# A change to a kernel

A Trainium2 kernel in raw Bass. Each change is traced through the code before it is run; then its result is given, and at the end why.

## The inputs

From the reference program:

~~~python
kernel_name = 'mk_xattn_ffn_d4_seqx_r4_a17d77'
~~~

The reference program's inputs, by name, type and shape:

~~~text
x: float32 [8, 256, 256]
ctx_1024: float32 [8, 77, 256]
fside_SxS2_0: float32 [256, 77]
L0_xattn_Wq: float32 [16, 256, 16]
L0_xattn_bq: float32 [16, 16]
L0_xattn_Wk: float32 [16, 256, 16]
L0_xattn_bk: float32 [16, 16]
L0_xattn_Wv: float32 [16, 256, 16]
L0_xattn_bv: float32 [16, 16]
L0_xattn_Wo: float32 [256, 256]
L0_xattn_bo: float32 [256]
L0_ffn_w1: float32 [1024, 256]
L0_ffn_conv_w: float32 [1024, 1, 3]
L0_ffn_conv_b: float32 [1024]
L0_ffn_w2: float32 [256, 1024]
L1_xattn_Wq: float32 [256, 256]
L1_xattn_Wk: float32 [256, 256]
L1_xattn_Wv: float32 [256, 256]
L1_xattn_Wp: float32 [256, 256]
L1_xattn_bp: float32 [256]
L1_xattn_ln_g: float32 [16]
L1_xattn_ln_b: float32 [16]
L1_ffn_in_proj_w: float32 [768, 256]
L1_ffn_in_proj_b: float32 [768]
L1_ffn_out_w: float32 [256, 256]
L1_ffn_out_b: float32 [256]
L1_ffn_gate_w: float32 [8, 256]
L1_ffn_gate_b: float32 [8]
L1_ffn_w1: float32 [8, 1024, 256]
L1_ffn_b1: float32 [8, 1024]
L1_ffn_w2: float32 [8, 256, 1024]
L1_ffn_b2: float32 [8, 256]
L1_ffn_ln1_g: float32 [256]
L1_ffn_ln1_b: float32 [256]
L1_ffn_ln2_g: float32 [256]
L1_ffn_ln2_b: float32 [256]
L2_xattn_Wq: float32 [256, 256]
L2_xattn_Wkv: float32 [256, 512]
L2_xattn_Wo: float32 [256, 256]
L2_xattn_rel_bias: float32 [32, 16]
L2_ffn_signatures_raw: float32 [64, 256]
L2_ffn_knot_values: float32 [8]
L2_ffn_temperature: float32 [1]
L2_ffn_compress_w1: float32 [256, 64]
L2_ffn_compress_b1: float32 [64]
L2_ffn_compress_w2: float32 [64, 2]
L2_ffn_compress_b2: float32 [2]
L2_ffn_spline_w1: float32 [64, 2, 16]
L2_ffn_spline_b1: float32 [64, 16]
L2_ffn_spline_w2: float32 [64, 16, 1]
L2_ffn_spline_b2: float32 [64, 1]
L2_ffn_directions: float32 [64, 256]
L2_ffn_norm_gamma: float32 [256]
L2_ffn_norm_beta: float32 [256]
L2_ffn_output_scale: float32 [1]
L3_ffn_weight: float32 [256, 256]
~~~

## The kernel

This version passes the check below. Parts that the changes do not touch are left out, as marked.

~~~python
# ... lines 1 to 3 stand in the diff
from concourse import mybir
F32 = mybir.dt.float32
BF16 = mybir.dt.bfloat16
U32 = mybir.dt.uint32
ALU = mybir.AluOpType
ACT = mybir.ActivationFunctionType
AX = mybir.AxisListType
P = 128
B = 8
S = 256
T = S // P
NT = B * T
D = 256
C = D // P
S2 = 77
H = 16
DH = D // H
# ... lines 21 to 23 left out
FC = FF // P
E = 8
G = 128
NTILES = 64
NCL = 8
TPC = NTILES // NCL
GRID = 16
COMP = 64
KNOTS = 8
BUCKETS = 32
NREL = S + S2 - 1
TABLE = 3 * GRID + GRID + 1 + D
EPS = 1e-5
ROUND = 1.5 * 2.0 ** 23
NORMS = ("ffn0", "norm2", "spline", "ctx3", "ffn3")
STAGES = ("att0", "ffn0", "att1", "qkv", "samp", "moe", "norm2", "att2", "route", "gates", "tail")
def relative_bucket(rel):
    half = BUCKETS // 2
# ... lines 42 to 51 left out
PACK1 = dict(before=P, in_w=C * 3 * D, in_b=3 * D, out_w=C * D, out_b=D, gate_w=C * E, gate_b=E, eb1=E * FC, eb2=D,
             ln1g=D, ln1b=D, ln2g=D, ln2b=D, onehot=NREL, rel=H)
PACK2 = dict(wq2=C * D, wk2=C * D, wv2=C * D, wo2=C * D,
             sig=D, knots=KNOTS, temp=1, oscale=1, cw1=C * COMP, cb1=1, cw2=2, cb2=2, table=TABLE,
             ng=D, nb=D, had=C * D, w3=C * D)
# ... lines 57 to 62 left out
        self.eng, self.sem, self.base, self.reg, self.per, self.n = eng, sem, 0, None, 0, 0
    def begin(self, reg, per):
        self.reg, self.per, self.n = reg, per, 0
# ... lines 66 to 69 left out
    def inc(self, ins):
        ins.then_inc(self.sem, 1)
        self.n += 1
        if self.reg is None:
            self.base += 1
            self.n = 0
    def sync(self):
        value = self.base + self.n
        if self.reg is not None:
            value = self.reg * self.per + value
        self.eng.wait_ge(self.sem, value)
    def link(self, ins):
        self.inc(ins)
        self.sync()
def program(nc, pack0, pack1, pack2, x_in, ctx_in, ctxT_in, w1T_in, w2T_in, ew1_in, ew2_in, out):
    with ExitStack() as ctx:
        def sb(name, shape, dt=F32):
            return ctx.enter_context(nc.sbuf_tensor(name, shape, dt))
        def sem(name):
            return ctx.enter_context(nc.semaphore(name))
        def sems(stage, *names):
            return {"stage": stage, **{n: sem(f"{stage}_{n}") for n in names}}
        X = sb("X", [P, NT, D])
        CTX = sb("CTX", [S2, B, D])
        CTXT = sb("CTXT", [P, C, B, S2])
        W0 = sb("W0", [P, N0])
        W1 = sb("W1", [P, N1])
# ... lines 97 to 99 left out
        identb = sb("identb", [P, P], BF16)
        neghalf = sb("neghalf", [P, NT * H])
        PS = ctx.enter_context(nc.psum_tensor("PS", [P, 8, 512], F32))
        assert N2 + KEEP0 <= N0, (N2 + KEEP0, N0)
        w = {}
        for tensor, pack, at in ((W0, PACK0, 0), (W1, PACK1, 0), (W0, PACK2, KEEP0)):
# ... lines 106 to 108 left out
        ident, ones, blk, iota = w["ident"], w["ones"], w["blk"], w["iota"]
        def kc(name, n):
            return w[name].rearrange("p (c n) -> p c n", c=C)
        def bank(b, n=512, at=0, parts=P):
            return PS[0:parts, b, at:at + n]
        class Cut:
            def __init__(self, tensor, at=0, end=None):
                self.t, self.at, self.end = tensor, at, end
            def __call__(self, n, parts=P, dt=F32):
                words = n if dt != BF16 else n // 2
                v = self.t[0:parts, self.at:self.at + words]
                self.at += words
                assert self.end is None or self.at <= self.end, (self.at, self.end)
                assert self.at <= self.t.shape[1], self.at
                return v.bitcast(BF16) if dt == BF16 else v
        small = sb("small", [P, 1024])
        csmall = Cut(small)
        stats = csmall(T * 6).rearrange("p (t s) -> p t s", t=T)
# ... lines 127 to 139 left out
        var_ready, rstd_ready, z_ready = (sem(n) for n in ("var_ready", "rstd_ready", "z_ready"))
        def nth(s, i):
            return i + B * NORMS.index(s["stage"])
        def ln_dve(ch, v, i, s, z, src=None):
# ... lines 144 to 172 left out
        CHUNKS = [min(P * c, HS - P) for c in range(NCH)]
# ... lines 174 to 184 left out
        QROWS = 32
# ... lines 186 to 210 left out
        cut = Cut(big, C * FF + FC * D, F_END)
# ... lines 212 to 274 left out
        def att_dve(v, ch, lay):
            s = at_
            def stats_of(j):
                b = j % 2
                if j >= 2:
                    v.wait_ge(s["z_ready"], SAMPLE(lay, j) - 1)
                for t in range(T):
                    ch.inc(v.bn_stats(a_stats[b][:, t, :], X[:, T * j + t, :]))
                ch.sync()
                for t in range(T):
                    ch.inc(v.bn_aggr(a_mv[b][:, t, :], a_stats[b][:, t, :]))
                ch.sync()
                v.tensor_scalar(a_ve[b], a_mv[b][:, :, 1], EPS, None, ALU.add).then_inc(s["var_ready"], 1)
# ... lines 288 to 319 left out
            def normed(u):
                o3 = bank(6 + u % 2, H * (DH + 1)).rearrange("p (h d) -> p h d", h=H)
                v.wait_ge(s["o_full"], PTILE(lay, u) + 1)
                if u:
                    v.wait_ge(s["on_ready"], PTILE(lay, u))
                ch.link(v.reciprocal(a_rec, o3[:, :, DH]))
                v.tensor_tensor(a_O.rearrange("p (h d) -> p h d", h=H), o3[:, :, 0:DH],
                                a_rec.unsqueeze(2).broadcast_to([P, H, DH]), ALU.mult).then_inc(s["on_ready"], 1)
# ... lines 328 to 332 left out
            def centered():
                v.wait_ge(in_ffn, 48)
                for name, wsum in zip(("wk1", "wq1"), a_wsum):
                    w3 = w[name].rearrange("p (g d) -> p g d", d=DH)
# ... lines 337 to 356 left out
            def keys_kept():
                for n in range(4):
                    m, half = n // 2, n % 2
                    v.wait_ge(s["k_psum"], 4 * lay + n + 1)
                    for w2 in range(2):
                        dst = a_KB[lay][:, m, w2, 4 * half:4 * half + 4, :].rearrange("p b s -> p (b s)")
                        src = bank(n, 4 * S2)
# ... lines 364 to 392 left out
            for u in range(NT + 1):
                i, odd = divmod(u, 2)
                if u >= 1:
                    normed(u - 1)
                if lay == 1 and odd and i + 2 < B:
                    head_normed(i + 2)
                if lay == 1 and not odd and i + 2 < B:
                    query_vars(i + 2)
                if u + 2 < NT:
                    scores(u + 2)
                if u >= 1:
# ... lines 404 to 409 stand in the diff
                        z_of(j)
                    else:
                        stats_of(j)
        def key_vars(v, ch, n):
            s = at_
            v.wait_ge(s["ksq_ready"], n + 1)
            ch.link(v.tensor_reduce(a_kvar[:, n * 2 * H:(n + 1) * 2 * H],
                                    a_ksq[:, n * 2 * D:(n + 1) * 2 * D].rearrange("p (g d) -> p g d", d=DH), AX.X, ALU.add))
# ... lines 418 to 429 left out
        def att_pool(g, lay):
# ... lines 431 to 434 left out
            def biased(j):
                bias = w["bo0" if lay == 0 else "bp1"].unsqueeze(1).broadcast_to([P, T, D])
                g.wait_ge(s["z_ready"], SAMPLE(lay, j) + 1)
                xs = X[:, T * j:T * j + T, :]
                g.tensor_tensor(xs, xs, bias, ALU.add).then_inc(s["xb_ready"], 1)
            def rstd_of(j):
                g.wait_ge(s["var_ready"], SAMPLE(lay, j) + 1)
                g.tensor_tensor(a_rstd[j % 2], a_ve[j % 2], neghalf[:, 0:T], ALU.pow).then_inc(s["rstd_ready"], 1)
# ... lines 443 to 490 left out
        def att_act(a, lay):
            s = at_
            scale = {0: DH ** -0.5, 1: 1.0, 2: 1.0}[lay]
            def taken(*key):
                a.wait_ge(s["ring_full"], ring[(lay,) + key] + 1)
            def extra(kind, j):
# ... lines 497 to 500 left out
                elif kind == "kt":
                    for m in range(C):
                        for w2 in range(2):
                            ins = a.activation(a_KB[lay][:, m, w2, j, :], bank(b, S2, m * S2), ACT.Identity,
                                               bias=a_bpar[:, w2:w2 + 1], scale=a_gpar[:, w2:w2 + 1])
# ... lines 506 to 672 left out
            def turned(u):
                pe.wait_ge(s["on_ready"], PTILE(lay, u) + 1)
                for c in range(C):
                    ins = pe.transpose(bank(6 + u % 2, P, c * P), a_O[:, c * P:(c + 1) * P], ident)
                ins.then_inc(s["ot_full"], 1)
# ... lines 678 to 724 left out
        cut = Cut(big)
# ... lines 726 to 731 left out
        cut = Cut(scr)
# ... lines 733 to 755 left out
        ffn0 = sems("ffn0", "wsum_ready", "wsum_psum", "taps_ready", "w_ready", "wide1_ready", "zT_psum", "zT_ready", "h_psum", "g_ready", "y_psum", "silu_ready", "amax_ready", "amaxT_psum",
                    "wide2_ready", "row2_psum", "row2_ready", "scaled_ready", "aq_ready", "o_psum", "o_kept")
        def ternary(ch, v, src, dst, inv):
            ch.link(v.tensor_scalar(src, src, inv, ROUND, ALU.mult, ALU.add))
            ch.link(v.tensor_scalar(src, src, ROUND, 1.0, ALU.subtract, ALU.min))
            ch.link(v.tensor_scalar(dst, src, -1.0, None, ALU.max))
# ... lines 762 to 764 left out
            def stats_of(i):
                b = i % 2
                for t in range(T):
                    ch.inc(v.bn_stats(f_stats[b][:, t, :], X[:, T * i + t, :]))
                ch.sync()
                for t in range(T):
                    ch.inc(v.bn_aggr(f_mv[b][:, t, :], f_stats[b][:, t, :]))
                ch.sync()
                v.tensor_scalar(f_ve[b], f_mv[b][:, :, 1], EPS, None, ALU.add).then_inc(var_ready, 1)
# ... lines 774 to 785 left out
                v.tensor_copy(f_wide1, f_deq.unsqueeze(2).broadcast_to([P, T, P])).then_inc(s["wide1_ready"], 1)
# ... lines 787 to 802 left out
                v.tensor_tensor(f_amax, f_top[:, 0, :], f_top[:, 1, :], ALU.max).then_inc(s["amax_ready"], 1)
# ... lines 804 to 842 left out
            v.sem_inc(s["w_ready"], 1)
# ... lines 844 to 865 left out
            def rstd_of(i):
                g.wait_ge(var_ready, i + 1)
                g.tensor_tensor(f_rstd[i % 2], f_ve[i % 2], neghalf[:, 0:T], ALU.pow).then_inc(rstd_ready, 1)
# ... lines 869 to 899 left out
            def normed(i):
                a.wait_ge(s["zT_psum"], i + 1)
                if i:
                    a.wait_ge(s["g_ready"], PAIRS * i)
                a.activation(f_row1, bank(4, S, S), ACT.Copy)
                a.activation(f_zT, bank(4).bitcast(BF16)[:, 0:C * S].rearrange("p (c s) -> p c s", c=C),
                             ACT.Copy).then_inc(s["zT_ready"], 1)
# ... lines 907 to 1024 left out
        cut = Cut(big)
# ... lines 1026 to 1029 left out
        cut = Cut(scr, FF * C + FC * D)
# ... lines 1031 to 1035 left out
        two = lambda view: [view() for _ in range(2)]
        cut = Cut(scr)
# ... lines 1038 to 1060 left out
        SLOT = sb("SLOT", [P, NT * 2], U32)
        SHARE = sb("SHARE", [P, NT, 2])
# ... lines 1063 to 1076 left out
        cut = Cut(scr, 8192)
# ... lines 1078 to 1087 left out
        qkv = sems("qkv", "var_ready", "rstd_ready", "z_ready", "zT_psum", "zT_ready", "qkv_psum", "q_evac", "v_evac", "z_kept", "bias_psum", "bias_ready")
# ... lines 1089 to 1097 left out
        def tiles(i, t=0, n=1):
# ... lines 1099 to 1117 left out
            v.tensor_scalar(q_rstd, q_mv[:, :, 1], EPS, None, ALU.add).then_inc(s["var_ready"], 1)
# ... lines 1119 to 1141 left out
            g.tensor_tensor(q_rstd, q_rstd, neghalf[:, 0:NT], ALU.pow).then_inc(s["rstd_ready"], 1)
# ... lines 1143 to 1150 left out
            a.sem_inc(s["zT_ready"], 2)
# ... lines 1152 to 1172 left out
            pe.sem_inc(s["zT_psum"], 2)
# ... lines 1174 to 1275 left out
                v.tensor_scalar(s_ve[u % 2], s_mv[u % 2][:, 1:2], EPS, None, ALU.add).then_inc(s["var_ready"], 1)
# ... lines 1277 to 1280 left out
            def normed(u):
                v.wait_ge(s["rstd_ready"], u + 1)
                v.wait_ge(s["y_taken"], turns(TAKES, u + 1))
                v.scalar_tensor_tensor(out=m_X1[:, tile_of(u), :], in0=s_yg[u % 2], scalar=s_rstd[u % 2], in1=w["ln1b"],
                                       op0=ALU.mult, op1=ALU.add).then_inc(s["x1_ready"], 1)
# ... lines 1286 to 1406 left out
            def rstd_of(u):
                g.wait_ge(s["var_ready"], u + 1)
                g.tensor_tensor(s_rstd[u % 2], s_ve[u % 2], neghalf[:, 0:1], ALU.pow).then_inc(s["rstd_ready"], 1)
# ... lines 1410 to 1485 left out
            def turned(u):
                pe.wait_ge(s["x1_ready"], u + 1)
                if u:
                    pe.wait_ge(s["xT_ready"], u)
                for c in range(C):
                    ins = pe.transpose(bank(7, P, c * P), m_X1[:, tile_of(u), c * P:(c + 1) * P], ident)
                ins.then_inc(s["xT_psum"], 1)
# ... lines 1493 to 1725 left out
            def rstd_of(i):
                g.wait_ge(var_ready, nth(s, i) + 1)
                g.tensor_tensor(n_rstd[i % 2], n_ve[i % 2], neghalf[:, 0:T], ALU.pow).then_inc(rstd_ready, 1)
# ... lines 1729 to 1771 left out
        cut = Cut(big)
        r_Z = cut(NT * D).rearrange("p (n d) -> p n d", n=NT)
        g_v, g_low, g_val, g_dif = (cut(NT * NCL) for _ in range(4))
        g_in, g_at = (cut(NT * NCL * (KNOTS - 1)).rearrange("p (n k) -> p n k", k=KNOTS - 1) for _ in range(2))
        r_OH = cut(NT * NTILES).rearrange("p (n c l) -> p n c l", n=NT, c=NCL)
        r_pick = cut(NT * NTILES)
        r_comp = cut(NT * 2).rearrange("p (n j) -> p n j", n=NT)
# ... lines 1779 to 1781 left out
        cut = Cut(scr)
# ... lines 1783 to 1791 left out
        r_h = [cut(S, parts=COMP) for _ in range(2)]
# ... lines 1793 to 1797 left out
        def route_dve(v, ch):
# ... lines 1799 to 1811 left out
            def stats_of(i):
                for t in range(T):
                    ch.inc(v.bn_stats(r_stats[i % 2][:, t, :], X[:, T * i + t, :]))
                ch.sync()
                for t in range(T):
                    ch.inc(v.bn_aggr(r_mv[i % 2][:, t, :], r_stats[i % 2][:, t, :]))
                ch.sync()
                v.tensor_scalar(r_ve[i % 2], r_mv[i % 2][:, :, 1], EPS, None, ALU.add).then_inc(s["var_ready"], 1)
            stats_of(0)
            stats_of(1)
            for i in range(B):
                v.wait_ge(s["rstd_ready"], i + 1)
# ... lines 1824 to 1832 left out
            v.tensor_tensor(r_comp, bank(3, NT * 2).rearrange("p (n j) -> p n j", n=NT), cb2, ALU.add).then_inc(s["cp_ready"], 1)
        def route_pool(g):
            s = route
            for i in range(B):
                g.wait_ge(s["var_ready"], i + 1)
                g.tensor_tensor(r_rstd[i % 2], r_ve[i % 2], neghalf[:, 0:T], ALU.pow).then_inc(s["rstd_ready"], 1)
        def route_act(a):
            s = route
            for i in range(B):
                a.wait_ge(s["zT_psum"], i + 1)
                a.activation(r_zT[i % 2], bank(0).rearrange("p (c n) -> p c n", c=C), ACT.Copy).then_inc(s["zT_ready"], 1)
                a.wait_ge(s["h_psum"], i + 1)
                a.activation(r_h[i % 2], bank(1 + i % 2, S, 0, COMP), ACT.Gelu, bias=w["cb1"][0:COMP, :]).then_inc(s["h_ready"], 1)
            a.wait_ge(s["cp_ready"], 1)
            a.activation(r_comp, r_comp, ACT.Tanh)
        def route_pe(pe):
            s = route
            cw1 = kc("cw1", COMP)
            pe.wait_ge(s["sig_ready"], 1)
            for c in range(C):
                ins = pe.transpose(bank(0, NTILES, c * NTILES), r_q[:, c * P:(c + 1) * P], ident[0:NTILES, 0:NTILES])
            ins.then_inc(s["sig_psum"], 1)
            pe.wait_ge(s["sigT_ready"], 1)
            def compressed(i):
                pe.wait_ge(s["h_ready"], i + 1)
                for t in range(T):
                    ins = pe.matmul(bank(3, 2, 2 * (T * i + t)), r_h[i % 2][:, t * P:(t + 1) * P], w["cw2"][0:COMP, :], start=True, stop=True)
                return ins
            for i in range(B):
                pe.wait_ge(s["z_kept"], i + 1)
                if i:
                    pe.wait_ge(s["zT_ready"], i)
                for t in range(T):
                    for c in range(C):
                        ins = pe.transpose(bank(0, P, c * S + t * P), r_Z[:, T * i + t, c * P:(c + 1) * P], ident)
                ins.then_inc(s["zT_psum"], 1)
                if i:
                    compressed(i - 1)
                pe.wait_ge(s["zT_ready"], i + 1)
                for k in range(C):
                    ins = pe.matmul(bank(1 + i % 2, S, 0, COMP), cw1[:, k, :], r_zT[i % 2][:, k, :], start=(k == 0), stop=(k == C - 1))
                ins.then_inc(s["h_psum"], 1)
# ... lines 1875 to 1880 left out
        def gates_dve(v, ch):
# ... lines 1882 to 1888 left out
            def calibrated(scores, turn):
                args = g_v.rearrange("p (b t c) -> p b t c", b=4, t=4) if turn == 0 else g_v.rearrange("p (n c) -> p n c", n=NT)
                v.tensor_scalar(args, scores, r_temp, -87.0, ALU.mult, ALU.max).then_inc(s["arg_ready"], 1)
                v.wait_ge(s["exp_ready"], turn + 1)
# ... lines 1893 to 1923 left out
            ch.link(v.tensor_reduce(r_sel, pick.rearrange("p n c l -> p n l c"), AX.X, ALU.add))
            first_max(calibrated(r_sel, 1), r_ohl)
            ch.link(v.tensor_tensor(r_OH, r_ohc.unsqueeze(3).broadcast_to([P, NT, NCL, TPC]),
                                    r_ohl.unsqueeze(2).broadcast_to([P, NT, NCL, TPC]), ALU.mult))
        def gates_pool(g):
            pass
        def gates_act(a):
            s = gates
# ... lines 1932 to 1949 stand in the diff
        f3_z = cut(T * D).rearrange("p (t d) -> p t d", t=T)
        f3_zT = cut(C * S).rearrange("p (c s) -> p c s", c=C)
# ... lines 1952 to 2221 stand in the diff
                sp.dma_start(out[i, :, :].rearrange("(t p) d -> p t d", p=P),
                             X[:, T * i:T * i + T, :]).then_inc(out_stored, 16)
            sp.wait_ge(out_stored, 16 * B)
        block = ctx.enter_context(nc.Block())
        @block.sync
        def _(sp):
            sp.dma_start(CTXT[:, :, :, :], ctxT_in.rearrange("(c p) b s -> p c b s", p=P)).then_inc(in_ctx, 16)
# ... lines 2229 to 2234 left out
            sp.dma_start(W1[:, :], pack1).then_inc(in_w2, 16)
# ... lines 2236 to 2241 left out
            sp.dma_start(CTX[:, :, :], ctx_in.rearrange("b s d -> s b d")).then_inc(in_ctx, 16)
# ... lines 2243 to 2380 left out
        ident=np.eye(P, dtype=np.float32), ones=np.ones((P, P), np.float32),
# ... lines 2382 to 2392 left out
        before=np.triu(np.ones((P, P), np.float32), 1),
        in_w=_rows(a["L1_ffn_in_proj_w"].T), in_b=_row(a["L1_ffn_in_proj_b"]),
        out_w=_rows(a["L1_ffn_out_w"].T), out_b=_row(a["L1_ffn_out_b"]),
# ... lines 2396 to 2408 left out
        oscale=_all(a["L2_ffn_output_scale"]), cw1=_rows(a["L2_ffn_compress_w1"]),
        cb1=_pad(a["L2_ffn_compress_b1"][:, None]), cw2=_pad(a["L2_ffn_compress_w2"]), cb2=_all(a["L2_ffn_compress_b2"]),
        table=np.concatenate([spline, spline], 0), ng=_all(a["L2_ffn_norm_gamma"]), nb=_all(a["L2_ffn_norm_beta"]),
# ... lines 2412 to 2420 left out
    for name, array in arrays.items():
        sent[name] = np.ascontiguousarray(array)
        args.append(nc.dram_tensor(name, array.shape, F32, kind="ExternalInput").ap())
# ... lines 2424 to 2427 left out
~~~

## The check

Each version is built for the chip and then run in the instruction-level simulator with its race detector on. The run must end, and the outputs must be finite and agree with the reference within bounds. A version can fail by a data race, a semaphore race, a deadlock, NaN or inf, wrong values, a read of memory that it has not written, or a refusal by the build. The simulator fills memory that was never written with NaN and refuses most reads of bytes that still belong to an earlier tile.

## Change 1, to the kernel above

~~~diff
--- before.py
+++ after.py
@@ -1,3 +1,4 @@
+import itertools
 from contextlib import ExitStack
 import numpy as np
 import concourse.bass as bass
@@ -404,6 +405,8 @@
                     residual(u - 1)
                 if lay == 0 and u == 5:
                     centered()
+                if lay == 2 and u in (12, 13):
+                    last_weights_dve(v, ch, u - 12)
                 j = i + AHEAD[lay] + 1
                 if j < B:
                     if odd:
@@ -1932,18 +1935,19 @@
             for turn in range(2):
                 a.wait_ge(s["arg_ready"], turn + 1)
                 a.activation(g_v, g_v, ACT.Exp, scale=-1.0).then_inc(s["exp_ready"], 1)
+                if turn == 0:
+                    last_weights_act(a)
         def gates_pe(pe):
-            pass
+            last_weights_pe(pe)
         cut = Cut(scr)
-        b_hh, b_h2 = (cut(T * GRID).rearrange("p (t g) -> p t g", t=T) for _ in range(2))
-        b_mag = cut(T)
+        b_hh, b_h2 = (cut(NT * GRID).rearrange("p (n g) -> p n g", n=NT) for _ in range(2))
+        b_mag = cut(NT)
+        b_oT, b_osT = (cut(B * P).rearrange("p (i n) -> p i n", i=B) for _ in range(2))
         b_y = cut(T * D).rearrange("p (t d) -> p t d", t=T)
-        b_xb = [cut(T * D).rearrange("p (t d) -> p t d", t=T) for _ in range(2)]
-        b_ohT = cut(P)
         b_ln = {}
         for kind in "scf":
             b_ln[kind] = (cut(T * 6).rearrange("p (t s) -> p t s", t=T), cut(T * 2).rearrange("p (t s) -> p t s", t=T),
-                          cut(T), cut(T))
+                          cut(T), cut(T), cut(T), cut(T))
         c_z = cut(T * D).rearrange("p (t d) -> p t d", t=T)
         c_zT = cut(C * S).rearrange("p (c s) -> p c s", c=C)
         c_aT = cut(S, parts=S2)
@@ -1952,270 +1956,313 @@
         h_q = cut(T * D).rearrange("p (t d) -> p t d", t=T)
         h_qb = cut(T * D, dt=BF16).rearrange("p (t d) -> p t d", t=T)
         h_qT = cut(C * S, dt=BF16).rearrange("p (c s) -> p c s", c=C)
+        h_y = [cut(T * D).rearrange("p (t d) -> p t d", t=T) for _ in range(2)]
+        cut = Cut(W1, P + PACK1["in_w"] + PACK1["in_b"] + PACK1["out_w"])
         h_n = cut(C * D).rearrange("p (c n) -> p c n", c=C)
         h_lt = cut(C * D).rearrange("p (c n) -> p c n", c=C)
         h_wb = cut(C * D, dt=BF16).rearrange("p (c n) -> p c n", c=C)
         h_w3T = cut(C * D, dt=BF16).rearrange("p (c n) -> p c n", c=C)
-        h_wide = cut(C * P).rearrange("p (c n) -> p c n", c=C)
+        h_wide = h_lt[:, :, 0:P]
         h_row = cut(D)
-        h_y = cut(T * D).rearrange("p (t d) -> p t d", t=T)
         h_wsc = csmall(C)
         h_winv = csmall(C)
         h_am = csmall(T)
-        h_sc = csmall(T)
+        h_sc = [csmall(T) for _ in range(2)]
         h_inv = csmall(T)
-        tail = sems("tail", "var_ready", "rstd_ready", "cz_ready",
-                    "fz_ready", "xb_ready", "par_psum", "par_used", "turn_psum", "turn_ready", "h_psum", "h_ready",
-                    "yc_psum", "yc_used", "w_ready", "wT_ready", "rot_psum", "q_ready", "qT_psum", "qT_ready",
+        h_round = csmall(2)
+        tail = sems("tail", "var_ready", "rstd_ready", "cz_ready", "fz_ready", "xb_ready", "par_psum", "o_psum", "o_ready",
+                    "h_psum", "h_ready", "yc_psum", "x2_ready", "w_ready", "wT_ready", "rot_psum", "q_ready", "qT_psum", "qT_ready",
                     "y3_psum", "x_ready")
+        for name, past in (("os_ready", "wide1_ready"), ("y_psum", "zT_psum"), ("y_used", "zT_ready"), ("x1_ready", "amax_ready"),
+                           ("c_psum", "amaxT_psum"), ("c_ready", "wide2_ready"), ("f_psum", "row2_psum"), ("f_ready", "row2_ready"),
+                           ("am_ready", "o_psum"), ("y3_used", "o_kept")):
+            tail[name] = ffn0[past]
+        PAST = ("os_ready", "y_psum", "y_used", "x1_ready", "c_psum", "c_ready", "f_psum", "f_ready", "am_ready", "y3_used")
+        def at(name, n):
+            return tail[name], n + (B if name in PAST else 0)
         def tail_norms():
-            for k in range(B + 1):
-                if k < B:
-                    yield ("s", k)
-                if k >= 1:
-                    yield ("f", k - 1)
-                if k < B:
-                    yield ("c", k)
-        b_norm = {key: n for n, key in enumerate(tail_norms())}
-        def tail_turns():
-            yield ("o", 0)
-            for k in range(B + 1):
-                if k + 1 < B:
-                    yield ("o", k + 1)
-                if k >= 1:
-                    yield ("f", k - 1)
-                if k < B:
-                    yield ("c", k)
-        b_turn = {key: n for n, key in enumerate(tail_turns())}
+            yield ("s", 0)
+            for j in range(B + 1):
+                if j < B:
+                    yield ("c", j)
+                if j >= 1:
+                    yield ("f", j - 1)
+                if j + 1 < B:
+                    yield ("s", j + 1)
+        b_var = {key: n + 1 for n, key in enumerate(tail_norms())}
+        b_rstd = {key: sum(1 if kind == "s" else 2 for kind, _ in itertools.islice(tail_norms(), n + 1))
+                  for n, key in enumerate(tail_norms())}
+        def rows(i):
+            return X[:, T * i:T * i + T, :]
+        def last_weights_dve(v, ch, part):
+            w3 = kc("w3", D)
+            if part == 0:
+                ch.inc(v.memset(h_round[:, 0:1], ROUND))
+                ch.inc(v.memset(h_round[:, 1:2], -ROUND))
+                ch.link(v.tensor_reduce(h_wsc, w3, AX.X, ALU.add, apply_absolute_value=True))
+                ch.link(v.tensor_scalar(h_wsc, h_wsc, 1.0 / D, 1e-5, ALU.mult, ALU.max))
+                ch.link(v.reciprocal(h_winv, h_wsc))
+                ch.link(v.tensor_tensor(h_n, w3, h_winv.unsqueeze(2).broadcast_to([P, C, D]), ALU.mult))
+                return
+            ch.inc(v.tensor_scalar(h_lt, h_n, -0.5, None, ALU.is_lt))
+            ch.link(v.tensor_scalar(h_n, h_n, 0.5, None, ALU.is_gt))
+            ch.link(v.tensor_tensor(h_wb, h_n, h_lt, ALU.subtract))
+            v.tensor_copy(h_wide, h_wsc.unsqueeze(2).broadcast_to([P, C, P])).then_inc(tail["w_ready"], 1)
+        def last_weights_pe(pe):
+            pe.wait_ge(tail["w_ready"], 1)
+            for o in range(C):
+                for c in range(C):
+                    pe.transpose(bank(0).bitcast(BF16)[:, c * D + o * P:c * D + (o + 1) * P],
+                                 h_wb[:, o, c * P:(c + 1) * P], identb[:, :])
+                ins = pe.transpose(bank(1, P, o * P), h_wide[:, o, :], ident)
+            ins.then_inc(qkv["bias_psum"], 1)
+        def last_weights_act(a):
+            a.wait_ge(qkv["bias_psum"], 2)
+            a.activation(h_w3T, bank(0).bitcast(BF16)[:, 0:C * D].rearrange("p (c n) -> p c n", c=C), ACT.Copy)
+            a.activation(h_row, bank(1, D), ACT.Copy).then_inc(tail["wT_ready"], 1)
         def tail_dve(v, ch):
             s = tail
-            w3 = kc("w3", D)
-            def stats_of(kind, i, src):
-                stats, mv_, ve_, rstd_ = b_ln[kind]
+            def magnitudes():
+                par = PS[:, 4:8, 0:4 * (4 * GRID + 1)].rearrange("p b (t k) -> p b t k", t=4)
+                by_bank = lambda m: m.rearrange("p (b t) g -> p b t g", b=4)
+                wide = [P, 4, 4, GRID]
+                comp, hh, h2 = by_bank(r_comp), by_bank(b_hh), by_bank(b_h2)
+                mag = b_mag.rearrange("p (b t) -> p b t", b=4)
+                v.wait_ge(s["par_psum"], 1)
+                ch.inc(v.tensor_tensor(hh, par[:, :, :, 0:GRID], comp[:, :, :, 0:1].broadcast_to(wide), ALU.mult))
+                ch.link(v.tensor_tensor(h2, par[:, :, :, GRID:2 * GRID], comp[:, :, :, 1:2].broadcast_to(wide), ALU.mult))
+                ch.link(v.tensor_tensor(b_hh, b_hh, b_h2, ALU.add))
+                ch.link(v.tensor_tensor(hh, par[:, :, :, 2 * GRID:3 * GRID], hh, ALU.add))
+                ch.link(v.tensor_scalar(b_hh, b_hh, 0.0, None, ALU.max))
+                ch.link(v.tensor_tensor(hh, par[:, :, :, 3 * GRID:4 * GRID], hh, ALU.mult))
+                ch.link(v.tensor_reduce(b_mag, b_hh, AX.X, ALU.add))
+                ch.link(v.tensor_tensor(mag, par[:, :, :, 4 * GRID], mag, ALU.add))
+                ch.link(v.tensor_scalar(b_mag, b_mag, w["oscale"], None, ALU.mult))
+                flat = r_OH.rearrange("p n c l -> p n (c l)")
+                for n in range(2):
+                    half = slice(n * NT // 2, (n + 1) * NT // 2)
+                    v.tensor_tensor(flat[:, half, :], flat[:, half, :], b_mag[:, half].unsqueeze(2).broadcast_to([P, NT // 2, NTILES]),
+                                    ALU.mult).then_inc(s["os_ready"], 1)
+            def stats_of(kind, src):
+                stats, mv_, ve_, rstd_, nm_, nmr_ = b_ln[kind]
                 for t in range(T):
                     ch.inc(v.bn_stats(stats[:, t, :], src(t)))
                 ch.sync()
                 for t in range(T):
                     ch.inc(v.bn_aggr(mv_[:, t, :], stats[:, t, :]))
                 ch.sync()
+                if kind != "s":
+                    v.tensor_scalar(nm_, mv_[:, :, 0], -1.0, None, ALU.mult)
                 v.tensor_scalar(ve_, mv_[:, :, 1], EPS, None, ALU.add).then_inc(s["var_ready"], 1)
-            def normed(kind, i, z):
-                stats, mv_, ve_, rstd_ = b_ln[kind]
-                v.wait_ge(s["rstd_ready"], b_norm[kind, i] + 1)
-                for t in range(T):
-                    ins = v.tensor_scalar(z[:, t, :], X[:, T * i + t, :], mv_[:, t, 0:1], rstd_[:, t:t + 1], ALU.subtract, ALU.mult)
-                ins.then_inc(s[kind + "z_ready"], 1)
             def curve(i):
-                par = PS[:, 0:2, 0:TABLE]
-                comp = r_comp[:, T * i:T * i + T, :]
-                wide = [P, T, GRID]
-                v.wait_ge(s["par_psum"], i + 1)
-                ch.inc(v.tensor_tensor(b_hh, par[:, :, 0:GRID], comp[:, :, 0:1].broadcast_to(wide), ALU.mult))
-                ch.link(v.tensor_tensor(b_h2, par[:, :, GRID:2 * GRID], comp[:, :, 1:2].broadcast_to(wide), ALU.mult))
-                ch.link(v.tensor_tensor(b_hh, b_hh, b_h2, ALU.add))
-                ch.link(v.tensor_tensor(b_hh, par[:, :, 2 * GRID:3 * GRID], b_hh, ALU.add))
-                ch.link(v.scalar_tensor_tensor(out=b_hh, in0=b_hh, scalar=0.0, in1=par[:, :, 3 * GRID:4 * GRID],
-                                               op0=ALU.max, op1=ALU.mult))
-                ch.link(v.tensor_reduce(b_mag, b_hh, AX.X, ALU.add))
-                ch.link(v.tensor_tensor(b_mag, par[:, :, 4 * GRID], b_mag, ALU.add))
-                ch.link(v.tensor_scalar(b_mag, b_mag, w["oscale"], None, ALU.mult))
-                for t in range(T):
-                    ins = v.scalar_tensor_tensor(out=b_y[:, t, :], in0=par[:, t, 4 * GRID + 1:TABLE], scalar=b_mag[:, t:t + 1],
-                                                 in1=r_Z[:, T * i + t, :], op0=ALU.mult, op1=ALU.add)
-                ins.then_inc(s["par_used"], 1)
-                v.wait_ge(s["par_used"], i + 1)
-                stats_of("s", i, lambda t: b_y[:, t, :])
+                mv_ = b_ln["s"][1]
+                v.wait_ge(*at("y_psum", i + 1))
+                if i:
+                    v.wait_ge(*at("x1_ready", i))
+                stats_of("s", lambda t: bank(i % 2, D, t * D))
+                for t in range(T):
+                    ins = v.scalar_tensor_tensor(out=b_y[:, t, :], in0=bank(i % 2, D, t * D), scalar=mv_[:, t, 0:1], in1=w["ng"],
+                                                 op0=ALU.subtract, op1=ALU.mult)
+                ins.then_inc(s["y_used"], 1)
             def curve_added(i):
-                stats, mv_, ve_, rstd_ = b_ln["s"]
-                v.wait_ge(s["rstd_ready"], b_norm["s", i] + 1)
+                rstd_ = b_ln["s"][3]
+                v.wait_ge(*at("y_used", i + 1))
+                v.wait_ge(s["rstd_ready"], b_rstd["s", i])
                 v.wait_ge(s["xb_ready"], i + 1)
                 for t in range(T):
-                    ch.inc(v.scalar_tensor_tensor(out=b_y[:, t, :], in0=b_y[:, t, :], scalar=mv_[:, t, 0:1], in1=w["ng"],
-                                                  op0=ALU.subtract, op1=ALU.mult))
-                ch.sync()
-                for t in range(T):
-                    ch.inc(v.scalar_tensor_tensor(out=X[:, T * i + t, :], in0=b_y[:, t, :], scalar=rstd_[:, t:t + 1],
-                                                  in1=b_xb[i % 2][:, t, :], op0=ALU.mult, op1=ALU.add))
-                ch.sync()
-                stats_of("c", i, lambda t: X[:, T * i + t, :])
-            def context_added(i):
+                    ins = v.scalar_tensor_tensor(out=X[:, T * i + t, :], in0=b_y[:, t, :], scalar=rstd_[:, t:t + 1],
+                                                 in1=X[:, T * i + t, :], op0=ALU.mult, op1=ALU.add)
+                ins.then_inc(s["x1_ready"], 1)
+                v.wait_ge(*at("x1_ready", i + 1))
+                stats_of("c", lambda t: X[:, T * i + t, :])
+            def mixed(i):
                 v.wait_ge(s["yc_psum"], i + 1)
-                xt = X[:, T * i:T * i + T, :]
-                v.tensor_tensor(xt, bank(4).rearrange("p (t d) -> p t d", t=T), xt, ALU.add).then_inc(s["yc_used"], 1)
-                v.wait_ge(s["yc_used"], i + 1)
-                stats_of("f", i, lambda t: X[:, T * i + t, :])
+                stats_of("f", lambda t: bank(4, D, t * D))
             def rotated(i):
                 v.wait_ge(s["rot_psum"], i + 1)
-                rot = bank(5).rearrange("p (t d) -> p t d", t=T)
-                ch.link(v.tensor_reduce(h_am, rot, AX.X, ALU.max, apply_absolute_value=True))
-                ch.link(v.tensor_scalar(h_sc, h_am, 1e-5, 1.0 / 7.0, ALU.max, ALU.mult))
-                ch.link(v.reciprocal(h_inv, h_sc))
-                for t in range(T):
-                    ch.inc(v.tensor_scalar(h_q[:, t, :], rot[:, t, :], h_inv[:, t:t + 1], ROUND, ALU.mult, ALU.add))
-                ch.sync()
-                v.tensor_scalar(h_qb, h_q, ROUND, None, ALU.subtract).then_inc(s["q_ready"], 1)
-            def ternary_added(i):
+                ch.link(v.tensor_reduce(h_am, bank(5).rearrange("p (t d) -> p t d", t=T), AX.X, ALU.max, apply_absolute_value=True))
+                ch.link(v.tensor_scalar(h_sc[i % 2], h_am, 1e-5, 1.0 / 7.0, ALU.max, ALU.mult))
+                v.reciprocal(h_inv, h_sc[i % 2]).then_inc(s["am_ready"], 1)
+            def ternary(i):
                 v.wait_ge(s["y3_psum"], i + 1)
-                for t in range(T):
-                    ch.inc(v.scalar_tensor_tensor(out=h_y[:, t, :], in0=bank(7, D, t * D), scalar=h_sc[:, t:t + 1], in1=h_row,
-                                                  op0=ALU.mult, op1=ALU.mult))
-                ch.sync()
-                xt = X[:, T * i:T * i + T, :]
-                v.tensor_tensor(xt, xt, h_y, ALU.add).then_inc(s["x_ready"], 1)
-                v.wait_ge(s["x_ready"], i + 1)
-            ch.link(v.tensor_reduce(h_wsc, w3, AX.X, ALU.add, apply_absolute_value=True))
-            ch.link(v.tensor_scalar(h_wsc, h_wsc, 1.0 / D, 1e-5, ALU.mult, ALU.max))
-            ch.inc(v.tensor_copy(h_wide, h_wsc.unsqueeze(2).broadcast_to([P, C, P])))
-            ch.link(v.reciprocal(h_winv, h_wsc))
-            ch.link(v.tensor_tensor(h_n, w3, h_winv.unsqueeze(2).broadcast_to([P, C, D]), ALU.mult))
-            ch.inc(v.tensor_scalar(h_lt, h_n, -0.5, None, ALU.is_lt))
-            ch.link(v.tensor_scalar(h_n, h_n, 0.5, None, ALU.is_gt))
-            v.tensor_tensor(h_wb, h_n, h_lt, ALU.subtract).then_inc(s["w_ready"], 1)
-            for k in range(B + 2):
-                if k < B:
-                    curve(k)
-                if k >= 2:
-                    rotated(k - 2)
-                if 1 <= k <= B:
-                    context_added(k - 1)
-                if k < B:
-                    curve_added(k)
-                if 1 <= k <= B:
-                    normed("f", k - 1, f3_z)
-                if k < B:
-                    normed("c", k, c_z)
-                if k >= 2:
-                    ternary_added(k - 2)
+                if i >= 2:
+                    v.wait_ge(s["x_ready"], i - 1)
+                for t in range(T):
+                    ins = v.scalar_tensor_tensor(out=h_y[i % 2][:, t, :], in0=bank(7, D, t * D), scalar=h_sc[i % 2][:, t:t + 1],
+                                                 in1=h_row, op0=ALU.mult, op1=ALU.mult)
+                ins.then_inc(s["y3_used"], 1)
+            magnitudes()
+            curve(0)
+            for j in range(B + 3):
+                if j < B:
+                    curve_added(j)
+                if 1 <= j <= B:
+                    mixed(j - 1)
+                if j + 1 < B:
+                    curve(j + 1)
+                if 0 <= j - 2 < B:
+                    rotated(j - 2)
+                if 0 <= j - 3 < B:
+                    ternary(j - 3)
         def tail_pool(g):
             s = tail
             def rstd_of(kind, i):
-                stats, mv_, ve_, rstd_ = b_ln[kind]
-                g.wait_ge(s["var_ready"], b_norm[kind, i] + 1)
+                stats, mv_, ve_, rstd_, nm_, nmr_ = b_ln[kind]
+                g.wait_ge(s["var_ready"], b_var[kind, i])
+                if kind != "s" and i:
+                    g.wait_ge(s[kind + "z_ready"], i)
                 g.tensor_tensor(rstd_, ve_, neghalf[:, 0:T], ALU.pow).then_inc(s["rstd_ready"], 1)
+                if kind != "s":
+                    g.wait_ge(s["rstd_ready"], b_rstd[kind, i] - 1)
+                    g.tensor_tensor(nmr_, nm_, rstd_, ALU.mult).then_inc(s["rstd_ready"], 1)
             def based(i):
-                if i >= 2:
-                    g.wait_ge(s["var_ready"], b_norm["c", i - 2] + 1)
-                g.tensor_tensor(b_xb[i % 2], X[:, T * i:T * i + T, :], w["nb"].unsqueeze(1).broadcast_to([P, T, D]),
-                                ALU.add).then_inc(s["xb_ready"], 1)
+                g.tensor_tensor(rows(i), rows(i), w["nb"].unsqueeze(1).broadcast_to([P, T, D]), ALU.add).then_inc(s["xb_ready"], 1)
+            def finished(i):
+                g.wait_ge(*at("y3_used", i + 1))
+                g.wait_ge(s["x2_ready"], i + 1)
+                g.tensor_tensor(rows(i), rows(i), h_y[i % 2], ALU.add).then_inc(s["x_ready"], 1)
             based(0)
-            for k in range(B + 1):
-                if k < B:
-                    rstd_of("s", k)
-                if k >= 1:
-                    rstd_of("f", k - 1)
-                if k < B:
-                    rstd_of("c", k)
-                if k + 1 < B:
-                    based(k + 1)
+            based(1)
+            rstd_of("s", 0)
+            for j in range(B + 3):
+                if j < B:
+                    rstd_of("c", j)
+                if 1 <= j <= B:
+                    rstd_of("f", j - 1)
+                if j + 1 < B:
+                    rstd_of("s", j + 1)
+                if j + 2 < B:
+                    based(j + 2)
+                if 0 <= j - 3 < B:
+                    finished(j - 3)
         def tail_act(a):
             s = tail
+            def normed(kind, i, z, src):
+                rstd_, nmr_ = b_ln[kind][3], b_ln[kind][5]
+                a.wait_ge(s["rstd_ready"], b_rstd[kind, i])
+                if i:
+                    a.wait_ge(*at(kind + "_psum", i))
+                for t in range(T):
+                    ins = a.activation(z[:, t, :], src(t), ACT.Identity, bias=nmr_[:, t:t + 1], scale=rstd_[:, t:t + 1])
+                ins.then_inc(s[kind + "z_ready"], 1)
             def turned(kind, i):
-                a.wait_ge(s["turn_psum"], b_turn[kind, i] + 1)
-                if kind == "o":
-                    ins = a.activation(b_ohT, bank(2, P), ACT.Copy)
-                else:
-                    ins = a.activation(c_zT if kind == "c" else f3_zT, bank(2).rearrange("p (c n) -> p c n", c=C), ACT.Copy)
-                ins.then_inc(s["turn_ready"], 1)
-            turned("o", 0)
-            a.wait_ge(qkv["bias_psum"], 2)
-            a.activation(h_w3T, bank(7).bitcast(BF16)[:, 0:C * D].rearrange("p (c n) -> p c n", c=C),
-                         ACT.Copy).then_inc(s["wT_ready"], 1)
-            a.activation(h_row, bank(6, D), ACT.Copy).then_inc(s["wT_ready"], 1)
-            for k in range(B + 2):
-                if k + 1 < B:
-                    turned("o", k + 1)
-                if k >= 2:
-                    a.wait_ge(s["qT_psum"], k - 1)
-                    a.activation(h_qT, bank(6).bitcast(BF16)[:, 0:C * S].rearrange("p (c s) -> p c s", c=C),
+                a.wait_ge(*at(kind + "_psum", i + 1))
+                a.activation(c_zT if kind == "c" else f3_zT, bank(2 if kind == "c" else 6).rearrange("p (c n) -> p c n", c=C),
+                             ACT.Copy).then_inc(s[kind + "_ready"], 1)
+            for n in range(4):
+                a.wait_ge(s["o_psum"], n + 1)
+                a.activation((b_oT if n < 2 else b_osT)[:, 4 * (n % 2):4 * (n % 2) + 4, :],
+                             bank(2 + n % 2).rearrange("p (i n) -> p i n", i=4), ACT.Copy).then_inc(s["o_ready"], 1)
+            for j in range(B + 3):
+                if 0 <= j - 3 < B:
+                    a.wait_ge(s["qT_psum"], j - 3 + 1)
+                    a.activation(h_qT, bank(3, S, S).bitcast(BF16).rearrange("p (c s) -> p c s", c=C),
                                  ACT.Copy).then_inc(s["qT_ready"], 1)
-                if 1 <= k <= B:
-                    turned("f", k - 1)
-                if k < B:
-                    turned("c", k)
-                    a.wait_ge(s["h_psum"], k + 1)
+                if j < B:
+                    normed("c", j, c_z, lambda t: X[:, T * j + t, :])
+                if 1 <= j <= B:
+                    normed("f", j - 1, f3_z, lambda t: bank(4, D, t * D))
+                if j < B:
+                    turned("c", j)
+                    a.wait_ge(s["h_psum"], j + 1)
                     a.activation(c_aT, bank(3, S, 0, S2), ACT.Gelu_apprx_tanh).then_inc(s["h_ready"], 1)
+                if 1 <= j <= B:
+                    a.activation(rows(j - 1), bank(4).rearrange("p (t d) -> p t d", t=T), ACT.Copy).then_inc(s["x2_ready"], 1)
+                    turned("f", j - 1)
+                if 0 <= j - 2 < B:
+                    i = j - 2
+                    a.wait_ge(*at("am_ready", i + 1))
+                    for t in range(T):
+                        ins = a.activation(h_q[:, t, :], bank(5, D, t * D), ACT.Identity, bias=h_round[:, 0:1], scale=h_inv[:, t:t + 1])
+                    ins.then_inc(s["q_ready"], 1)
+                    a.wait_ge(s["q_ready"], 2 * i + 1)
+                    a.activation(h_qb, h_q, ACT.Identity, bias=h_round[:, 1:2]).then_inc(s["q_ready"], 1)
         def tail_pe(pe):
             pe.wait_ge(in_ctx, 32)
             s = tail
             had = kc("had", D)
+            NPAR = 4 * GRID + 1
+            def curve(i):
+                pe.wait_ge(s["o_ready"], 3 + i // 4)
+                if i >= 2:
+                    pe.wait_ge(*at("y_used", i - 1))
+                for t in range(T):
+                    lanes = slice(t * NTILES, (t + 1) * NTILES)
+                    pe.matmul(bank(i % 2, D, t * D), ident, r_Z[:, T * i + t, :], start=True, stop=False)
+                    ins = pe.matmul(bank(i % 2, D, t * D), b_osT[lanes, i, :], w["table"][lanes, NPAR:TABLE], start=False, stop=True)
+                ins.then_inc(s["y_psum"], 1)
             def turn(kind, i):
-                n = b_turn[kind, i]
-                if n:
-                    pe.wait_ge(s["turn_ready"], n)
-                if kind == "o":
-                    ins = pe.transpose(bank(2, P), r_OH[:, T * i:T * i + T, :, :].rearrange("p n c l -> p (n c l)"), ident)
-                else:
-                    z = c_z if kind == "c" else f3_z
-                    pe.wait_ge(s[kind + "z_ready"], i + 1)
+                z = c_z if kind == "c" else f3_z
+                pe.wait_ge(s[kind + "z_ready"], i + 1)
+                if i:
+                    pe.wait_ge(*at(kind + "_ready", i))
+                for t in range(T):
+                    for c in range(C):
+                        ins = pe.transpose(bank(2 if kind == "c" else 6, P, c * S + t * P), z[:, t, c * P:(c + 1) * P], ident)
+                ins.then_inc(s[kind + "_psum"], 1)
+            def onehots(n):
+                for i in range(4 * n, 4 * n + 4):
+                    ins = pe.transpose(bank(2 + n, P, (i % 4) * P), r_OH[:, T * i:T * i + T, :, :].rearrange("p n c l -> p (n c l)"), ident)
+                ins.then_inc(s["o_psum"], 1)
+            onehots(0)
+            onehots(1)
+            for n in range(NT):
+                if n % 8 == 0:
+                    pe.wait_ge(s["o_ready"], n // 8 + 1)
+                lanes = slice((n % T) * NTILES, (n % T + 1) * NTILES)
+                ins = pe.matmul(bank(4 + n // 4, NPAR, (n % 4) * NPAR), b_oT[lanes, n // T, :], w["table"][lanes, 0:NPAR],
+                                start=True, stop=True)
+            ins.then_inc(s["par_psum"], 1)
+            for n in range(2):
+                pe.wait_ge(*at("os_ready", n + 1))
+                onehots(n)
+            curve(0)
+            curve(1)
+            for j in range(B + 3):
+                if 0 <= j - 3 < B:
+                    i = j - 3
+                    pe.wait_ge(s["q_ready"], 2 * i + 2)
                     for t in range(T):
                         for c in range(C):
-                            ins = pe.transpose(bank(2, P, c * S + t * P), z[:, t, c * P:(c + 1) * P], ident)
-                ins.then_inc(s["turn_psum"], 1)
-            def parameters(i):
-                pe.wait_ge(s["turn_ready"], b_turn["o", i] + 1)
-                if i:
-                    pe.wait_ge(s["par_used"], i)
-                for t in range(T):
-                    ins = pe.matmul(bank(t, TABLE), b_ohT[t * NTILES:(t + 1) * NTILES, :], w["table"][t * NTILES:(t + 1) * NTILES, :],
-                                    start=True, stop=True)
-                ins.then_inc(s["par_psum"], 1)
-            turn("o", 0)
-            parameters(0)
-            pe.wait_ge(s["w_ready"], 1)
-            for o in range(C):
-                for c in range(C):
-                    pe.transpose(bank(7).bitcast(BF16)[:, c * D + o * P:c * D + (o + 1) * P],
-                                 h_wb[:, o, c * P:(c + 1) * P], identb[:, :])
-                ins = pe.transpose(bank(6, P, o * P), h_wide[:, o, :], ident)
-            ins.then_inc(qkv["bias_psum"], 1)
-            for k in range(B + 2):
-                if k + 1 < B:
-                    turn("o", k + 1)
-                    parameters(k + 1)
-                if k >= 2:
-                    i = k - 2
-                    pe.wait_ge(s["q_ready"], i + 1)
-                    if i == 0:
-                        pe.wait_ge(s["wT_ready"], 2)
-                    else:
-                        pe.wait_ge(s["qT_ready"], i)
-                    for t in range(T):
-                        for c in range(C):
-                            ins = pe.transpose(bank(6).bitcast(BF16)[:, c * S + t * P:c * S + (t + 1) * P],
+                            ins = pe.transpose(bank(3, S, S).bitcast(BF16)[:, c * S + t * P:c * S + (t + 1) * P],
                                                h_qb[:, t, c * P:(c + 1) * P], identb[:, :])
                     ins.then_inc(s["qT_psum"], 1)
                     pe.wait_ge(s["qT_ready"], i + 1)
                     if i:
-                        pe.wait_ge(s["x_ready"], i)
+                        pe.wait_ge(*at("y3_used", i))
                     for t in range(T):
                         for c in range(C):
                             ins = pe.matmul(bank(7, D, t * D), h_qT[:, c, t * P:(t + 1) * P], h_w3T[:, c, :], start=(c == 0), stop=(c == C - 1))
                     ins.then_inc(s["y3_psum"], 1)
-                if 1 <= k <= B:
-                    i = k - 1
-                    turn("f", i)
-                    pe.wait_ge(s["turn_ready"], b_turn["f", i] + 1)
+                if j < B:
+                    turn("c", j)
+                if 1 <= j <= B:
+                    turn("f", j - 1)
+                if j < B:
+                    pe.wait_ge(*at("c_ready", j + 1))
+                    for c in range(C):
+                        ins = pe.matmul(bank(3, S, 0, S2), CTXT[:, c, j, :], c_zT[:, c, :], start=(c == 0), stop=(c == C - 1))
+                    ins.then_inc(s["h_psum"], 1)
+                if 1 <= j <= B:
+                    i = j - 1
+                    pe.wait_ge(*at("f_ready", i + 1))
                     if i:
-                        pe.wait_ge(s["q_ready"], i)
+                        pe.wait_ge(s["q_ready"], 2 * i - 1)
                     for t in range(T):
                         for c in range(C):
                             ins = pe.matmul(bank(5, D, t * D), f3_zT[:, c, t * P:(t + 1) * P], had[:, c, :], start=(c == 0), stop=(c == C - 1))
                     ins.then_inc(s["rot_psum"], 1)
-                if k < B:
-                    turn("c", k)
-                    pe.wait_ge(s["turn_ready"], b_turn["c", k] + 1)
-                    if k:
-                        pe.wait_ge(s["h_ready"], k)
-                    for c in range(C):
-                        ins = pe.matmul(bank(3, S, 0, S2), CTXT[:, c, k, :], c_zT[:, c, :], start=(c == 0), stop=(c == C - 1))
-                    ins.then_inc(s["h_psum"], 1)
-                if k < B:
-                    pe.wait_ge(s["h_ready"], k + 1)
-                    if k:
-                        pe.wait_ge(s["yc_used"], k)
+                if j < B:
+                    if j:
+                        pe.wait_ge(s["x2_ready"], j)
+                    pe.wait_ge(*at("x1_ready", j + 1))
+                    pe.wait_ge(s["h_ready"], j + 1)
                     for t in range(T):
-                        ins = pe.matmul(bank(4, D, t * D), c_aT[:, t * P:(t + 1) * P], CTX[:, k, :], start=True, stop=True)
+                        pe.matmul(bank(4, D, t * D), ident, X[:, T * j + t, :], start=True, stop=False)
+                        ins = pe.matmul(bank(4, D, t * D), c_aT[:, t * P:(t + 1) * P], CTX[:, j, :], start=False, stop=True)
                     ins.then_inc(s["yc_psum"], 1)
+                if j + 2 < B:
+                    curve(j + 2)
         def out_sp(sp):
             for i in range(B):
                 sp.wait_ge(tail["x_ready"], i + 1)
~~~

### Trace

**Step 1. Hunks in order.**
- Line 1: imports `itertools`.
- `att_dve`: calls `last_weights_dve` at `lay == 2`, `u` = 12 and 13.
- `gates_act` and `gates_pe`: the weight transposes move here, into banks 0 and 1, using `w_ready`, `bias_psum` and `wT_ready`.
- Buffers: `b_hh`, `b_h2` and `b_mag` cover NT tiles. `b_oT` and `b_osT` are new, `h_y` and `h_sc` are doubled. `h_n` to `h_row` move into `W1`, and `h_wide` aliases `h_lt`.
- Semaphores: ten `ffn0` semaphores are reused with offset B through `at`. `b_var` and `b_rstd` are new.
- `tail_dve`, `tail_pool`, `tail_act` and `tail_pe` are rewritten. Banks 4 to 7 first hold `par`, 0 and 1 the curve, 2 the c turn, 6 the f turn. Bank 3 holds both h and qT, 4 yc, 5 rot, 7 y3.

**Step 2. `W1` region.** The cut starts at 128+1536+768+512 = 2944 words. It takes 512+512+256+256+256 = 1792 words and ends at 4736.
After `out_w` the pack holds `out_b` 256, `gate_w` 16, `gate_b` 8, `eb1`, `eb2` 256, four norm rows 1024, `onehot` 332 and `rel` 16. That is 1908 plus `eb1`, so the cut fits.
`h_n` and `h_lt` span 2944 to 3968. `onehot` begins at 4504 plus `eb1` or later, so only `h_row` (4480 to 4736, written in gates) can reach it. The readers of `onehot` are left out.

**Step 3. `last_weights_dve`.** Does `tensor_copy(h_wide, …)` overwrite `h_lt` before the subtraction reads it? `ch.link(v.tensor_tensor(h_wb, h_n, h_lt, …))` waits for completion first. The `is_lt` read and the in-place `is_gt` write of `h_n` are the old pair, unchanged. The wait for `pack2`, which carries `w3`, is left out.

**Step 4. Weights in gates.** PE writes banks 0 and 1 after `w_ready` 1, and ACT copies after `bias_psum` 2. `wT_ready` is incremented but the old wait `wT_ready >= 2` is gone. The tail reads of `h_w3T` and `h_row` are later than ACT increments such as `o_ready`, which PE waits on. The VectorE use of banks in gates is left out.

**Step 5. Reused counts.** The printed increments of `wide1_ready`, `zT_ready` and `amax_ready` sit in per-sample functions, consistent with B = 8. The others are left out.
The norm order is s0, c0, s1, c1, f0, s2, and so on. This gives `b_var` = 1, 2, 3, 4, 5, 6 and `b_rstd` = 1, 3, 4, 6, 8, 9.
VectorE issues curve(0), then c0, s1 at j=0, then c1, f0, s2 at j=1. Pool follows the same order. At j=8 only f7 remains. The counts agree.

**Step 6. The new parameter loop.**
`pe.matmul(bank(4 + n // 4, NPAR, (n % 4) * NPAR), b_oT[lanes, n // T, :], w["table"][lanes, 0:NPAR], …)` with NTILES = 64 and NPAR = 65:
- n=0: rows 0–63, bank 4, columns 0–64.
- n=1: rows 64–127, bank 4, columns 65–129.
- n=2: rows 0–63, bank 4, columns 130–194.
- n=8: rows 0–63, bank 6, after `o_ready` 2.
- n=15: rows 64–127, bank 7, columns 195–259.

Each output covers all 128 partitions. Do neighbouring matmuls collide in a bank? The only waits are at n=0 and n=8, so n=0 and n=1 are issued back to back from different row tiles into bank 4.
The Trainium skill, "PSUM — Partial Sum Buffer", states that different row tiles cannot access one bank at the same time and that software must synchronise them. It reports a collision error when measured at four or more columns. The Trainium skill, "TensorE: Matmul & The Clock Gate", states that matmuls on distinct row groups run concurrently, starting about 4 ns apart, so program order does not separate them.
The old `parameters` wrote `bank(t, TABLE)`, one bank per row tile, and thereby avoided this. The new loop has two unordered writes to one bank and quadrant, on every schedule. This is a PSUM bank conflict.

**Step 7. Second `onehots`.** PE rewrites banks 2 and 3 after `os_ready`. The parameter loop already waited for `o_ready` 1 and 2, so the ACT reads are done. The in-place scaling of `r_OH` follows `par_psum`, which follows the first transposes.

**Step 8. PE `curve`.** curve(0) waits for `o_ready` 3 and curve(4) for 4, matching the `b_osT` halves. Bank `i % 2` is guarded by `y_used` i−1.
Within one bank the sequence is: full-array ident matmul, rows 0–63, full-array, rows 64–127. A full-array matmul separates the two row tiles, or so it is assumed here. Group t=0 is complete before t=1 sets `start=True`, so clearing the bits loses nothing.

**Step 9. Bank 4.** `par` is read before `os_ready`, which PE has awaited before any yc write. In the loop, yc(j) waits for `x2_ready` j, the ACT copy of sample j−1.
VectorE `mixed(j-1)` reads the bank before `var_ready`, which leads through Pool `rstd_ready` to ACT `normed("f")`. The two readers are therefore ordered.
ACT overwrites `rows(j-1)` after yc(j−1) has read it, through the same chain.

**Step 10. Bank 3.** qT(i) is written at PE iteration j = i+3. The gelu read of h(j−1) finished earlier, since yc(j−1) waited for `h_ready` j. The ACT copy of qT(i) finishes before h(j) is written, since PE waits for `qT_ready` i+1. The next qT write waits on the same chain.

**Step 11. Bank 5 and scales.** rot(i) waits for `q_ready` 2i−1, the ACT read of rot(i−1), which follows `am_ready`.
`rotated(i)` rewrites `h_inv` after `rot_psum` i+1, which follows `q_ready` 2i−1.
Does ACT rewrite `h_qb`(i) under the transposes of i−1? At ACT iteration j = i+2 the first wait is `qT_psum` i, so those transposes are complete. `h_sc[i % 2]` is rewritten two samples later on the same engine, after `ternary(i-2)` one iteration before, and the first `ch.link` in `rotated(i)` waits past that read.

**Step 12. Pool and X.** `based(i)` adds `nb` in place once, and `curve_added` waits for `xb_ready` i+1. `rstd_of` for c and f waits for the previous `z_ready` before rewriting `rstd_`. `finished(i)` waits for `y3_used` and `x2_ready`, and `ternary` waits for `x_ready` i−1 before reusing `h_y`.
Possible hazard: `stats_of("c")` for i+1 rewrites `nm_`, which Pool read for c(i). `curve_added(i+1)` waits for `b_rstd["s", i+1]`, which Pool raises after both c(i) increments, so it is ordered. For f, `mixed(i+1)` follows `curve_added(i+2)`, which waits on a count past f(i). For i+1 = 7, `yc_psum` 8 follows `x2_ready` 7.

**Step 13. Deadlock.** At j=0: VectorE c0, Pool, ACT `normed`, PE `turn`, ACT `turned`, PE h, gelu, yc. VectorE curve(1) needs `y_psum` 2, issued before the loop. At j=1 PE rot(0) needs `f_ready`, which ACT raises after gelu(1), whose matmul precedes it. No cycle appears.

**Step 14. Weighing.** The counts and the cross-engine chains close on printed lines. The fault found is in step 6: alternating row tiles write banks 4 to 7 without a wait, on every schedule and early in the tail. The unseen `ffn0` totals are a lesser risk. The forecast is a PSUM bank conflict, reported as a data race.

Verdict before the run: it fails with a data race (chance of passing: 25 in 100).

### Result

The version failed with a data race.

~~~text
PsumBankConflict: PSUM bank conflict (core 0): PE WRITE(PS) and the earlier PE WRITE(PS) both use PSUM bank 4, partitions 0-31, and nothing orders them: the earlier instruction is PE instruction #4107 and engine PE is only synchronized with PE instructions through #4102. PSUM collision: two Tensor Engine matmuls from different row tiles (stationary operands at SBUF partitions 0 and 64, tiling mode 64x128) write the same PSUM bank quadrant (partitions 0-127 and 0-127) without ordering. The PE array runs different row tiles of one tiling mode concurrently; on trn2 this is NRT error 1004 (PSUM_COLLISION) at 4 or more fp32 columns per matmul and silently wrong sums at 1-2 columns.
Prior Instruction I-8384 :  PE Matmult wait:S[tail_o_ready]>=1 out=[dt.float32@PS_set+2048:[[4096, 128], [1, 65]]] in=[dt.float32@W0_set+2775:[[5384, 64], [1, 65]], dt.float32@scr_set+528:[[12288, 64], [1, 128]]] start_tensor_calc=True stop_tensor_calc=True tile_size=(64, 128) tile_position=(0, 0) 
Current Instruction I-8385 :  PE Matmult out=[dt.float32@PS_set+2113:[[4096, 128], [1, 65]]] in=[dt.float32@W0_set+347351:[[5384, 64], [1, 65]], dt.float32@scr_set+786960:[[12288, 64], [1, 128]]] start_tensor_calc=True stop_tensor_calc=True tile_size=(64, 128) tile_position=(64, 0) 
~~~

## Trying a fix

Step 6 found it: I-8384 and I-8385 are n=0 and n=1, rows 0 and 64, bank 4. A repair must make one row tile finish first; two waited passes keep the layout. Step 8's table matmuls share a bank likewise, separated only by `ident`; they get a wait too.

~~~diff
--- before.py
+++ after.py
@@ -2029,5 +2029,5 @@
                 comp, hh, h2 = by_bank(r_comp), by_bank(b_hh), by_bank(b_h2)
                 mag = b_mag.rearrange("p (b t) -> p b t", b=4)
-                v.wait_ge(s["par_psum"], 1)
+                v.wait_ge(s["par_psum"], T)
                 ch.inc(v.tensor_tensor(hh, par[:, :, :, 0:GRID], comp[:, :, :, 0:1].broadcast_to(wide), ALU.mult))
                 ch.link(v.tensor_tensor(h2, par[:, :, :, GRID:2 * GRID], comp[:, :, :, 1:2].broadcast_to(wide), ALU.mult))
@@ -2057,5 +2057,5 @@
             def curve(i):
                 mv_ = b_ln["s"][1]
-                v.wait_ge(*at("y_psum", i + 1))
+                v.wait_ge(*at("y_psum", T * (i + 1)))
                 if i:
                     v.wait_ge(*at("x1_ready", i))
@@ -2189,7 +2189,9 @@
                 for t in range(T):
                     lanes = slice(t * NTILES, (t + 1) * NTILES)
+                    if t:
+                        pe.wait_ge(*at("y_psum", T * i + t))
                     pe.matmul(bank(i % 2, D, t * D), ident, r_Z[:, T * i + t, :], start=True, stop=False)
                     ins = pe.matmul(bank(i % 2, D, t * D), b_osT[lanes, i, :], w["table"][lanes, NPAR:TABLE], start=False, stop=True)
-                ins.then_inc(s["y_psum"], 1)
+                    ins.then_inc(s["y_psum"], 1)
             def turn(kind, i):
                 z = c_z if kind == "c" else f3_z
@@ -2207,11 +2209,14 @@
             onehots(0)
             onehots(1)
-            for n in range(NT):
-                if n % 8 == 0:
-                    pe.wait_ge(s["o_ready"], n // 8 + 1)
-                lanes = slice((n % T) * NTILES, (n % T + 1) * NTILES)
-                ins = pe.matmul(bank(4 + n // 4, NPAR, (n % 4) * NPAR), b_oT[lanes, n // T, :], w["table"][lanes, 0:NPAR],
-                                start=True, stop=True)
-            ins.then_inc(s["par_psum"], 1)
+            for t in range(T):
+                if t:
+                    pe.wait_ge(s["par_psum"], t)
+                lanes = slice(t * NTILES, (t + 1) * NTILES)
+                for n in range(t, NT, T):
+                    if t == 0 and n % 8 == 0:
+                        pe.wait_ge(s["o_ready"], n // 8 + 1)
+                    ins = pe.matmul(bank(4 + n // 4, NPAR, (n % 4) * NPAR), b_oT[lanes, n // T, :], w["table"][lanes, 0:NPAR],
+                                    start=True, stop=True)
+                ins.then_inc(s["par_psum"], 1)
             for n in range(2):
                 pe.wait_ge(*at("os_ready", n + 1))
~~~

The odd tiles start only after `par_psum` 1, raised by the last even tile, and VectorE waits for 2. In `curve` the second tile waits for the first, and VectorE waits for B + 2(i + 1). No buffer moves. The `y_psum` offset rests on `zT_psum` likely ending at B. The rest of the tail never ran, so a hidden fault is the main risk; a pass is somewhat likelier than not. Chance of passing: 66 in 100.

The patched version passed the check.

The run confirms that waits between the row tiles clear the reported conflict; it was not run on a chip. The patch cures the fault with real ordering and keeps the change's layout. In the parameter loop and in `curve` it holds the second row tile until the first has finished. Making one row tile finish first was one choice and not a must: a bank of its own for each row tile, as before the change, would also remove the fault. The `curve` hunk was not tested alone, so its need is unproven. The `zT_psum` total was a guess at left-out lines.

## Why change 1 failed

The rule comes from the Trainium skill, "PSUM — Partial Sum Buffer": different row tiles may not access one bank at the same time, and software must order them. Before the change, `bank(t, TABLE)` gave each row tile a bank of its own. The fault is real on a chip: that page reports error 1004 from 4 columns up, and these matmuls write 65.

The trace in hindsight. The forecast was right, and step 6 decided it.

Step 8 closed on a guess, "A full-array matmul separates the two row tiles". The patched version puts a wait there, so no run tested that guess; whether a second conflict stood there stays open.

Steps 2 to 5 rested partly on left-out lines: readers of `onehot`, the `pack2` wait, VectorE's banks in gates and the `ffn0` totals. The patched version leaves those as the change had them, apart from doubling the tail's count on `y_psum`, and passes, which settles these doubts for the simulator only.

To carry over. When a change packs row-tiled matmuls into shared PSUM banks, list bank, quadrant and row tile for each trip. Matmuls from different row tiles of one tiling mode that write one quadrant of a bank need separate banks, a wait on the earlier matmul's completion or an explicit drain, since TensorE program order does not separate them.
